# A change to a kernel

A Trainium2 kernel in raw Bass. Each change is traced through the code before it is run; then its result is given, and at the end why.

## The inputs

From the reference program:

~~~python
kernel_name = 'mk_gnn_ffn_d1_gnn_r8_7a2eb6'
~~~

The reference program's inputs, by name, type and shape:

~~~text
x: float32 [1250, 1024]
src: int32 [40000]
dst: int32 [40000]
L0_gnn_W_self0: float32 [1024, 1024]
L0_gnn_W_neigh0: float32 [1024, 1024]
L0_gnn_b0: float32 [1024]
L0_gnn_W_self1: float32 [1024, 1024]
L0_gnn_W_neigh1: float32 [1024, 1024]
L0_gnn_b1: float32 [1024]
L0_ffn_rw1: float32 [1024, 1024]
L0_ffn_rb1: float32 [1024]
L0_ffn_rw2: float32 [1024, 8]
L0_ffn_rb2: float32 [8]
L0_ffn_ew1: float32 [8, 1024, 256]
L0_ffn_eb1: float32 [8, 256]
L0_ffn_ew2: float32 [8, 256, 1024]
L0_ffn_eb2: float32 [8, 1024]
~~~

## The kernel

This version passes the check below. Parts that the changes do not touch are left out, as marked.

~~~python
from contextlib import ExitStack
import concourse.bass as bass
from concourse import mybir
F32 = mybir.dt.float32
F32R = mybir.dt.float32r
BF16 = mybir.dt.bfloat16
F16 = mybir.dt.float16
I32 = mybir.dt.int32
U16 = mybir.dt.uint16
ALU = mybir.AluOpType
ACT = mybir.ActivationFunctionType
AX = mybir.AxisListType
ds = bass.ds
N = 1250
D = 1024
P = 125
NT = N // P
# ... lines 18 to 22 left out
NW = N // W
# ... lines 24 to 29 left out
PAIR = 2
# ... lines 31 to 39 left out
SLOT = (0, 1, 2, 3, 0, 1, 2, 3, 4, 0)
SLOTS_ROW = 5
NX = 8
HID = 256
AHEAD = 4
TOP = 2
M = 256
NS = (TOP * N + NX * (M - 1)) // M
SUB = M // 128
# ... lines 49 to 57 left out
def by_rows(e, dst, src, done):
    for a, b in ((0, 112), (112, P)):
        e.dma_start(dst[a:b], src[a:b]).then_inc(done, 16)
def skewed(e, n, head, tail):
    pipeline(e, n, (0, head), (1, tail))
def build(nc, I, out):
    ctx = ExitStack()
    with ctx:
# ... lines 66 to 68 left out
        def sem(name):
            return ctx.enter_context(nc.semaphore(name))
        top = nc.sbuf_base + (-nc.sbuf_base) % 32
        R_H, R_A, R_ACC, R_SLAB, R_WORK = (top + x for x in (0, 80000, 130016, 155040, 179616))
        R_CONST = R_WORK + 25344
        class Region:
            def __init__(self, at):
                self.at = at
            def __call__(self, name, shape, dt):
                t = nc.alloc_sbuf_tensor_at(name, shape, dt, offset=self.at)
# ... lines 79 to 81 left out
                self.at += size + (-size) % 32
                return t
        C = Region(R_CONST)
        ident = C("ident", [128, 128], F32)
        ones = C("ones", [128, 128], F32)
        bias = C("bias", [128, 3, KT], F32)
        ones_r = C("ones_r", [P, 128], F32R)
        rw2 = C("rw2", [128, KT, NX], F32)
        mv = C("mv", [P, 2, 2], F32)
# ... lines 91 to 97 stand in the diff
        zero = C("zero", [128, 1], F32)
        dinv_c = C("dinv_c", [P, NT], F32)
        assert C.at <= R_CONST + 3072
# ... lines 101 to 105 left out
        S = Region(R_WORK)
# ... lines 107 to 124 left out
        assert S.at <= R_CONST
        S = Region(R_ACC)
# ... lines 127 to 130 left out
        S = Region(R_SLAB + 12288)
        d_rows = S("d_rows", [80, 4, P], I32)
        s_rows = S("s_rows", [80, 4, P], I32)
        S = Region(R_SLAB + 20480)
        d_rowf = S("d_rowf", [80, 4, P], F32)
        s_rowf = S("s_rowf", [80, 4, P], F32)
        S = Region(R_CONST + 3072)
        tabj = S("tabj", [1, FAST], I32)
        tabc = S("tabc", [1, FAST], I32)
        L = Region(R_ACC)
        xn = L("xn", [P, 2, D], F32)
        xin = L("xin", [P, AHEAD, D], F32)
        L = Region(R_SLAB)
# ... lines 144 to 146 left out
        L = Region(R_WORK)
# ... lines 148 to 152 left out
        L = Region(R_ACC)
        layer_out = L("layer_out", [128, N], F32)
        L = Region(R_ACC)
# ... lines 156 to 159 left out
        L = Region(R_H)
# ... lines 161 to 163 left out
        n1_at = [L.at, R_SLAB + 2688]
        n1_raw, n1_hi, n1_lo = [], [], []
        for name, at in zip(("wn", "ws"), n1_at):
            L = Region(at)
            n1_hi.append(L(f"{name}_hi", [128, KT, TW], F32R))
            n1_raw.append(Region(L.at)(f"{name}_raw", [128, KT, TW], F32))
            n1_lo.append(L(f"{name}_lo", [128, KT, TW], F32R))
            assert L.at <= (R_A, R_WORK)[name == "ws"]
        L = Region(n1_at[0] + 8 * KT * TW)
        b1t = L("b1t", [P, TW], F32)
        assert L.at <= R_A
        L = Region(R_ACC)
        z_hi = L("z_hi", [P, NT, TW], F32R)
        s_rows1 = L("s_rows1", [P, NT, TW], F32)
        assert L.at <= n1_at[1]
        L = Region(R_WORK)
# ... lines 180 to 182 left out
        rstd2 = L("rstd2", [P, NT, 4], F32)
        rwp = L("rwp", [128, KT, 2 * NX], F32R)
        assert L.at <= R_CONST
        L = Region(n1_at[1])
# ... lines 187 to 189 left out
        rw_at = [L.at, R_WORK]
        rw_raw, rw_hi, rw_lo = [], [], []
        for u, at in enumerate(rw_at):
            L = Region(at)
            rw_hi.append(L(f"rw_hi{u}", [128, KT, 128], F32R))
            rw_raw.append(Region(L.at)(f"rw_raw{u}", [128, KT, 128], F32))
            rw_lo.append(L(f"rw_lo{u}", [128, KT, 128], F32R))
        assert L.at <= R_WORK + 4 * NT * TW
        L = Region(R_A)
        hidden = L("hidden", [128, 2, N], F32)
        base = L("base", [P, 2, D], F32)
        hd_hi = L("hd_hi", [128, 2, N], F32R)
        hd_lo = L("hd_lo", [128, 2, N], F32R)
        lg16 = L("lg16", [2 * NX, N], F32)
        assert L.at <= R_ACC
        S = Region(R_CONST + 3072)
        rb2b = S("rb2b", [P, NX], F32)
        eb1c = S("eb1c", [128, NX * HK], F32)
        ids_i = S("ids_i", [128, NS * SUB], I32)
        to_i = S("to_i", [128, NS * SUB], I32)
        padi = S("padi", [128, NS * SUB], I32)
        padf = S("padf", [128, NS * SUB], F32)
        tok_of = S("tok_of", [128, NS * SUB], F32)
        slot_w = S("slot_w", [128, NS * SUB], F32)
        step_x = S("step_x", [1, NS], I32)
        w3 = S("w3", [P, 3, TOP * NT], BF16)
        parts3 = S("parts3", [128, 3 * NS * SUB], F32)
        S = Region(R_ACC + 33824)
        toki = S("toki", [P, TOP, NT, 2], I32)
        tok16 = S("tok16", [P, TOP, NT, 2], F16)
        seqi = S("seqi", [P, 128], I32)
        seqh = S("seqh", [P, 128], F16)
        codei = S("codei", [P, NX], I32)
        code = S("code", [P, NX], F32)
        stepi = S("stepi", [1, NS], I32)
# ... lines 225 to 230 stand in the diff
        coded = S("coded", [P, NT, NX], F32)
        best = S("best", [P, NT], F32)
        rest = S("rest", [P, NT, NX], F32)
# ... lines 234 to 239 stand in the diff
        cum = S("cum", [P, NT, NX], F32)
        chosen = S("chosen", [P, TOP, NT, NX], F32)
        slotf = S("slotf", [P, TOP, NT], F32)
        weight = S("weight", [P, TOP, NT], F32)
        share = S("share", [P, NT], F32)
        block_ = S("block_", [P, TOP, NT], F32)
        block2 = S("block2", [P, TOP * NT, 2], F16)
        slot2 = S("slot2", [P, TOP * NT, 2], F16)
        step_past = S("step_past", [1, NS, NX - 1], F32)
        step_f = S("step_f", [1, NS], F32)
        block_hot = S("block_hot", [P, TOP * NT, NS * SUB], F16)
        block_tok = S("block_tok", [P, TOP * NT, NS * SUB], F16)
        place_hot = S("place_hot", [P, TOP * NT, 128], F16)
        assert S.at <= R_WORK
        S = Region(R_WORK + 8800)
        place_b = S("place_b", [P, TOP * NT, 128], BF16)
        block_w = S("block_w", [P, TOP * NT, 3, NS * SUB], BF16)
        assert S.at <= R_WORK + 21888
        S = Region(R_H)
# ... lines 259 to 264 left out
        x_rows = S("x_rows", [128, 2, SUB, D], F32)
        xt_hi = S("xt_hi", [128, 2, KT, M], F32R)
        eb2_all = S("eb2_all", [128, NX, D], F32)
        assert S.at <= R_ACC + 33824
        xt_lo = S("xt_lo", [128, 2, KT, M], F32R)
        hid_lo = Region(S.at)("hid_lo", [128, 2, HK, M], F32R)
        hid = S("hid", [128, 2, HK, M], F32)
        hid_hi = S("hid_hi", [128, 2, HK, M], F32R)
        assert S.at <= R_WORK + 8800
        o_rows = S("o_rows", [128, 2, SUB, D], F32)
        assert S.at <= R_CONST
        ps = ctx.enter_context(nc.psum_tensor("ps", [128, 8, 512], F32))
        y_d = nc.dram_tensor("y_d", (KT, 2, P, NT, 128), F32, kind="Internal").ap()
        self_d = nc.dram_tensor("self_d", (KT, 128, N), F32, kind="Internal").ap()
        x2_d = nc.dram_tensor("x2_d", (N, D), F32, kind="Internal").ap()
        t_d = nc.dram_tensor("t_d", (N, D), F32, kind="Internal").ap()
        s_id = sem("s_id")
# ... lines 282 to 289 left out
        def _(e):
            e.memset(zero[:], 0.0).then_inc(s_id, 1)
            e.memset(ident[:], 0.0).then_inc(s_id, 1)
            e.wait_ge(s_id, 2)
            e.affine_select(out=ident[:], in_=ident[:], compare_op=ALU.not_equal, fill=1.0, base=0,
# ... lines 295 to 305 stand in the diff
            for b, name in ((0, "L0_gnn_b0"), (2, "L0_ffn_rb1")):
                e.dma_start(bias[:, b, :], I[name].rearrange("(k p) -> p k", p=128),
                            allow_slow_non_contiguous=True).then_inc(s_small[3 + b // 2], 16)
# ... lines 309 to 315 left out
        def _(e):
# ... lines 317 to 321 left out
            e.wait_ge(s_id, 1)
            e.activation(adj[:].rearrange("p t n -> p (t n)"), zero[0:P, :].to_broadcast([P, NT * N]), ACT.Copy).then_inc(s_az, 1)
        @on("gpsimd")
        def _(e):
            e.memset(d_next[:], 1 << 20).then_inc(s_ones, 1)
            e.iota(seq_i[:], [[1, KW]], base=0, channel_multiplier=0).then_inc(s_iota, 1)
            e.iota(step_i[:], [[1, FAST]], base=0, channel_multiplier=0).then_inc(s_iota, 1)
            e.iota(edge_i[:], [[1, 1]], base=0, channel_multiplier=W).then_inc(s_iota, 1)
# ... lines 330 to 334 left out
            e.affine_select(out=earlier[:], in_=earlier[:], compare_op=ALU.is_gt, fill=0.0, base=0,
                            pattern=[[1, NW]], channel_multiplier=-1).then_inc(s_iota, 1)
            e.affine_select(out=differ[:], in_=ident[0:NW, 0:NW], compare_op=ALU.not_equal, fill=-1.0, base=-1,
                            pattern=[[1, NW]], channel_multiplier=-1).then_inc(s_iota, 1)
        @on("vector")
        def _(e):
# ... lines 341 to 345 left out
            def link(ins):
                n[0] += 1
                ins.then_inc(s_tb, 1)
                e.wait_ge(s_tb, n[0])
            def rounded(out, in_, d):
                link(e.tensor_scalar(out, in_, 1.0 / d, 0.5 / d - 0.5, ALU.mult, ALU.add))
# ... lines 352 to 365 left out
            link(e.tensor_scalar(runs, runs, 1.0 / G, 0.5 - 0.5 / G, ALU.mult, ALU.add))
# ... lines 367 to 371 left out
            link(e.scalar_tensor_tensor(out=scol[:, 0:NCH], in0=key[:, 0:NCH], scalar=-float(P), in1=scol[:, 0:NCH],
                                        op0=ALU.mult, op1=ALU.add))
            link(e.scalar_tensor_tensor(out=key[:, 0:NCH], in0=key[:, 0:NCH], scalar=float(W), in1=dcol[:],
                                        op0=ALU.mult, op1=ALU.add))
            rounded(part[:], dcol[:], W)
            link(e.scalar_tensor_tensor(out=key[:, 0:NCH], in0=part[:], scalar=float(SPAN - W), in1=key[:, 0:NCH],
                                        op0=ALU.mult, op1=ALU.add))
            e.wait_ge(s_etp, 4)
            link(e.tensor_copy(first_, ps[0:NW, 4, 0:1]))
            link(e.scalar_tensor_tensor(out=o, in0=first_, scalar=-float(G), in1=c0, op0=ALU.mult, op1=ALU.add))
# ... lines 382 to 385 left out
            link(e.tensor_scalar(past_d[:], past[:], dd, None, ALU.mult))
            e.sem_inc(s_ecast, 1)
            e.wait_ge(s_seq, 48)
            link(e.tensor_tensor(junk[:], d_seq[:], d_next[:], ALU.is_gt))
# ... lines 390 to 392 left out
            link(e.tensor_scalar(window[:], ps[0:P, 5, 0:FAST], -float(SPAN), float(SPAN), ALU.mult, ALU.add))
            link(e.tensor_scalar(tabj[:], ps[0:1, 5, 0:FAST], 1.0, None, ALU.subtract))
            e.wait_ge(s_etp, 7)
            link(e.tensor_scalar(col[0:1, 14:15], ps[0:1, 4, 16:17], 0.0, None, ALU.is_gt))
            link(e.tensor_copy(flagi[:, 0:1], col[0:1, 14:15]))
            link(e.tensor_scalar(col[0:1, 13:14], col[0:1, 14:15], float(NCH), None, ALU.mult))
            link(e.scalar_tensor_tensor(out=junk[0:1, 0:FAST], in0=step_n[0:1, :], scalar=float(G),
                                        in1=ps[0:1, 5, 256:256 + FAST], op0=ALU.mult, op1=ALU.add))
# ... lines 401 to 405 left out
        def _(e):
            e.wait_ge(s_id, 3)
            e.wait_ge(s_ones, 1)
            def turn(i, rows):
                e.wait_ge(s_ecast, i + 1)
                for t in range(4):
                    mm = e.transpose(ps[0:P, i, 80 * t:80 * t + 80], rows[:, t, :], ident[0:80, 0:80])
# ... lines 413 to 415 left out
            for bank, row in ((2, 0), (3, P - 1)):
                mm = e.matmul(ps[0:NW, bank, 0:NCH], ident[0:P, row:row + 1].to_broadcast([P, NW]), dcol[:],
# ... lines 418 to 426 left out
            for at, t in ((0, past), (256, past_d)):
                mm = e.matmul(ps[0:P, 5, at:at + FAST], ones[0:NW, 0:P], t[:], start=True, stop=True)
# ... lines 429 to 452 left out
        def layer_norm(tag, src, between):
# ... lines 454 to 485 left out
            def _(e):
# ... lines 487 to 498 left out
                def inverse(i, u):
# ... lines 500 to 502 left out
                    e.scalar_tensor_tensor(out=rstd[:, u, 2:3], in0=mv[:, u, 0:1], scalar=-1.0,
                                           in1=rstd[:, u, 1:2], op0=ALU.mult, op1=ALU.mult).then_inc(st, 1)
# ... lines 505 to 562 left out
        class Counts:
# ... lines 564 to 573 left out
            def place(self, e, n, b, c, base):
# ... lines 575 to 577 left out
                e.activation(key_now[:, b, :, :], twice(key), ACT.Identity, bias=base).then_inc(self.now, 1)
# ... lines 579 to 604 left out
        def unsorted(engine):
            @on(engine)
            def _(e):
# ... lines 608 to 612 left out
                base = col[:, 9:10]
                flag = e.value_load(flagi[0:1, 0:1], min_val=0, max_val=1)
                with e.If(flag):
                    with e.Fori(0, NW) as j:
                        n = j * ROUNDS
                        with e.Fori(0, ROUNDS // (2 * PAIR)) as r:
                            for b in range(0, 2 * PAIR, PAIR):
                                at = r * (2 * PAIR) + b
# ... lines 621 to 629 left out
                        if engine == "scalar":
                            wait_apart(e, any_order.now, n + ROUNDS)
                            e.activation(base, base, ACT.Identity, bias=col[:, 15:16]).then_inc(moved, 1)
# ... lines 633 to 639 left out
        for engine in ("scalar", "vector", "tensor"):
# ... lines 641 to 870 left out
        tile_of = lambda i: slice(i * P, (i + 1) * P)
# ... lines 872 to 891 left out
        def tile_high(e, n, k0=0, k1=KT):
            i, u = n % NT, n % 2
            e.activation(hs_hi[:, u, k0:k1, :], h1[:, k0:k1, tile_of(i)], ACT.Copy).then_inc(hs_h, 1)
# ... lines 895 to 914 left out
        def _(e):
# ... lines 916 to 918 left out
            def load(i):
                u = i % 2
                e.wait_ge(u_done, 3 * i + 3)
                for t, d in zip(held[1 - u], (y_d[ds(i, 1), 0], y_d[ds(i, 1), 1], self_d[ds(i, 1)])):
                    if t.dtype == F32R:
                        by_rows(e, t[:].bitcast(F32), d.rearrange("a p t n -> p (a t) n"), y_in[1 - u])
# ... lines 925 to 940 left out
        def _(e):
# ... lines 942 to 945 left out
            for i in range(KT - 1):
                u, q = i % 2, i // 2
                if i == 1:
                    e.wait_ge(u_done, 5)
                    for t in range(NT):
                        mm = e.matmul(ps[0:P, 7, t:t + 1], dinv_row[0:1, tile_of(t)], ones[0:1, 0:1], start=True, stop=True,
                                      skip_group_check=True)
# ... lines 953 to 956 left out
        def _(e):
            def total(n, banks, self_, between=lambda c: None):
                for c, (a, w) in enumerate(COLS):
# ... lines 960 to 962 left out
                    e.tensor_tensor(layer_out[:, a:a + w], ps[:, banks[c], 0:w], dinv_row[:, a:a + w], ALU.mult).then_inc(part_done, 1)
# ... lines 964 to 992 left out
        def _(e):
            def relu(n, k, between=lambda c: None):
                for c, (a, w) in enumerate(COLS):
# ... lines 996 to 1019 left out
        l2_v = sem("l2_v")
        l2_sq = sem("l2_sq")
        l2_sum = sem("l2_sum")
        row_in = [sem(f"row_in{r}") for r in range(SLOTS_ROW)]
        x3_st = [sem(f"x3_st{r}") for r in range(SLOTS_ROW)]
        b_in = [sem(f"b_in{u}") for u in range(2)]
        b_st = [sem(f"b_st{u}") for u in range(2)]
# ... lines 1027 to 1039 left out
        used = lambda j: SLOT[:j].count(SLOT[j])
        LAST = NT * (NQ - 1)
        @on("sync")
        def _(e):
            def residual_store(q, g):
# ... lines 1045 to 1047 left out
                by_rows(e, x2_view[:, t:t + n, a:a + w], s_rows1[:, t:t + n, 0:w], s_st[g])
# ... lines 1049 to 1065 left out
            def row_load(j):
                r = SLOT[j]
                if used(j):
                    e.wait_ge(x3_st[r], 32 * used(j))
                elif r >= 3:
                    e.wait_ge(s_agg, LAST + 4 * (r - 2) - (r == 3))
                by_rows(e, rowbuf[r][:, 0:LATER], x2_d[tile_of(j), 0:LATER], row_in[r])
            def slab_load(m):
                e.dma_start(rw_raw[m % 2][:], rw1_view[:, :, 128 * m:128 * m + 128]).then_inc(r_in[m % 2], 16)
            def t_store(j):
                e.wait_ge(xr, j + 1)
                by_rows(e, t_d[tile_of(j), :], xn2[:, j % 2, :], t_st[j % 2])
            def third_store(j):
# ... lines 1079 to 1093 stand in the diff
            row_load(0)
            row_load(1)
            e.wait_ge(sn_full, LAST + NT)
            row_load(2)
            slab_load(0)
            for j in range(NT):
                if 0 < j < NT - 2:
                    row_load(j + 2)
                third_store(j)
                t_store(j)
# ... lines 1104 to 1120 stand in the diff
                    for r in range(SLOTS_ROW):
                        e.wait_ge(x3_st[r], 32 * SLOT.count(r))
                    e.dma_start(eb2_all[:], I["L0_ffn_eb2"].partition_broadcast(128)).then_inc(g_b2, 16)
        @on("gpsimd")
        def _(e):
            for q in range(NQ):
                w = THIRDS[q][1]
                e.wait_ge(b1_in, 16 * q + 16)
                for g, (t, n) in enumerate(GROUPS):
                    e.wait_ge(s_in[g], 32 * q + 32)
# ... lines 1131 to 1136 stand in the diff
            return h[:, 4 * g:4 * g + 4, tile_of(j)]
        @on("tensor")
        def _(e):
            big = e.value_load(flagi[0:1, 1:2], min_val=0, max_val=1)
            def rows(n, v, ks):
                u, w = n % 2, THIRDS[n // NT][1]
                for k in ks:
                    for p, (ht, wt) in enumerate(((hs_hi, n1_hi), (hs_hi, n1_lo), (hs_lo, n1_hi))):
# ... lines 1145 to 1171 left out
            def neighbours(n, parts, adj_):
# ... lines 1173 to 1179 left out
                for k in range(NT):
                    for p, z in enumerate(parts):
                        mm = e.matmul(ps[0:P, 2 + n % 2, 0:w], adj_[:, k, tile_of(j)], z[:, k, 0:w],
# ... lines 1183 to 1191 left out
            def turn(j):
                u = j % 2
                e.wait_ge(xr, j + 1)
                for g in range(2):
                    if j >= 2:
                        e.wait_ge(lo, 2 * j + g - 3)
                    for k in range(4):
                        mm = e.transpose(ps[:, 4 + 2 * u + g, k * P:k * P + P],
                                         xn2[:, u, 128 * (4 * g + k):128 * (4 * g + k + 1)], ident[0:P, 0:P])
# ... lines 1201 to 1214 left out
            def logits(i):
# ... lines 1216 to 1219 left out
                e.matmul(ps[0:2 * NX, 5 + c, 0:w], rwp[:, m, :], hd_hi[:, u, a:a + w], start=(m == 0), stop=False,
                         skip_group_check=True)
                e.matmul(ps[0:NX, 5 + c, 0:w], rwp[:, m, 0:NX], hd_lo[:, u, a:a + w], start=False, stop=(m == KT - 1),
# ... lines 1223 to 1230 stand in the diff
                    products(NT * q + i)
                if q < NQ - 1:
                    aggregated(range(NT * q, NT * q + NT))
# ... lines 1234 to 1264 left out
        def _(e):
            def deviation(j):
                u = j % 2
                e.wait_ge(l2_v, 3 * j + 1)
                e.activation(rstd2[:, j, 0:1], mv[:, u, 1:2], ACT.Sqrt, bias=epst[0:P, :]).then_inc(l2_sq, 1)
            def normal(j):
                u, r = j % 2, SLOT[j]
                e.wait_ge(l2_v, 3 * j + 3)
                e.wait_ge(row_in[r], 32 * used(j) + 32)
# ... lines 1274 to 1276 left out
                e.activation(xn2[:, u, :], rowbuf[r][:], ACT.Identity, bias=rstd2[:, j, 2:3],
                             scale=rstd2[:, j, 1:2]).then_inc(xr, 1)
# ... lines 1279 to 1303 left out
            def logits_out(c):
                a, w = COLS[c]
                wait_apart(e, r_log, CHUNKS - 2 + c)
                e.activation(lg16[:, a:a + w], ps[0:2 * NX, 5 + c, 0:w], ACT.Copy).then_inc(r_hh, 1)
# ... lines 1308 to 1348 left out
        def _(e):
# ... lines 1350 to 1353 left out
            def summed(n, cols):
# ... lines 1355 to 1358 left out
                e.scalar_tensor_tensor(out=cols, in0=ps[0:P, 2 + n % 2, 0:w], scalar=dinv_c[:, j:j + 1], in1=s_rows1[:, j, 0:w],
                                       op0=ALU.mult, op1=ALU.add).then_inc(s_agg, 1)
            def inverse(j):
                u = j % 2
                e.wait_ge(l2_sq, j + 1)
                e.reciprocal(rstd2[:, j, 1:2], rstd2[:, j, 0:1]).then_inc(l2_v, 1)
                e.wait_ge(l2_v, 3 * j + 2)
                e.scalar_tensor_tensor(out=rstd2[:, j, 2:3], in0=mv[:, u, 0:1], scalar=-1.0,
                                       in1=rstd2[:, j, 1:2], op0=ALU.mult, op1=ALU.mult).then_inc(l2_v, 1)
# ... lines 1368 to 1376 left out
            def hidden_low(i):
                m, c = divmod(i, 3)
                u = m % 2
                a, w = COLS[c]
# ... lines 1381 to 1391 stand in the diff
                for i in range(NT):
                    n = NT * q + i
                    e.wait_ge(z_h, n + 1)
# ... lines 1395 to 1402 left out
                for j in range(NT):
# ... lines 1404 to 1412 left out
                    if used(j):
                        e.wait_ge(x3_st[SLOT[j]], 32 * used(j))
                    cols = rowbuf[SLOT[j]][:, LATER:D]
# ... lines 1416 to 1418 left out
                    e.bn_aggr(mv[:, j % 2, :], stats2[:, j, :, :].rearrange("p a b -> p (a b)")).then_inc(l2_v, 1)
# ... lines 1420 to 1431 left out
            e.tensor_scalar(rstd2[:, :, 3:4], rstd2[:, :, 1:2], 1.0, None, ALU.add).then_inc(l2_v, 1)
            e.wait_ge(l2_v, 3 * NT + 1)
            for m in range(KT):
                if m > 0:
                    hidden_low(3 * m)
                if m + 1 < KT:
# ... lines 1438 to 1446 stand in the diff
                e.wait_ge(b_st[u], 32 * (NT // 2))
        g_c = sem("g_c")
        g_v = sem("g_v")
        g_ls = sem("g_ls")
        g_act = sem("g_act")
        g_dve = sem("g_dve")
        g_pe = sem("g_pe")
        g_x = sem("g_x")
# ... lines 1455 to 1460 stand in the diff
        def _(e):
            e.dma_start(rb2b[:], I["L0_ffn_rb2"].partition_broadcast(P)).then_inc(g_eb, 16)
            e.dma_start(eb1c[:], I["L0_ffn_eb1"].rearrange("e (k p) -> p (e k)", p=128),
                        allow_slow_non_contiguous=True).then_inc(g_eb, 16)
        @on("gpsimd")
        def _(e):
# ... lines 1467 to 1469 left out
            e.memset(belowm[:], float(M)).then_inc(g_c, 1)
            e.memset(before[:], 1.0).then_inc(g_c, 1)
            e.memset(all_b[:], 1.0).then_inc(g_c, 1)
            e.iota(toki[:], [[0, TOP], [P, NT], [0, 2]], base=1, channel_multiplier=1).then_inc(g_c, 1)
            e.iota(seqi[:], [[1, 128]], base=0, channel_multiplier=0).then_inc(g_c, 1)
            e.iota(padi[:], [[0, NS], [128, SUB]], base=N + 1, channel_multiplier=1).then_inc(g_c, 1)
            e.iota(codei[:], [[-1, NX]], base=NX, channel_multiplier=0).then_inc(g_c, 1)
            e.iota(stepi[:], [[M, NS]], base=0, channel_multiplier=0).then_inc(g_c, 1)
            e.wait_ge(g_c, 8)
            e.affine_select(out=belowm[:], in_=belowm[:], compare_op=ALU.is_gt, fill=0.0, base=0,
                            pattern=[[1, NX], [-1, NX]], channel_multiplier=0).then_inc(g_c, 1)
            e.affine_select(out=before[:], in_=before[:], compare_op=ALU.is_gt, fill=0.0, base=0,
                            pattern=[[1, P]], channel_multiplier=-1).then_inc(g_c, 1)
            e.tensor_copy(tok16[:], toki[:]).then_inc(g_c, 1)
            e.tensor_copy(seqh[:], seqi[:]).then_inc(g_c, 1)
            e.tensor_copy(padf[:], padi[:]).then_inc(g_c, 1)
            e.tensor_copy(code[:], codei[:]).then_inc(g_c, 1)
# ... lines 1487 to 1492 stand in the diff
            def link(ins):
# ... lines 1494 to 1504 stand in the diff
                link(e.tensor_tensor(coded[:], coded[:], over(code[:], NT), ALU.mult))
                link(e.tensor_reduce(best[:], coded[:], AX.X, ALU.max))
            first_of(0, logit[:])
            link(e.tensor_tensor(sel[:, 0], coded[:], each(best[:]), ALU.is_equal))
            link(e.scalar_tensor_tensor(out=rest[:], in0=sel[:, 0], scalar=-3.0e38, in1=logit[:], op0=ALU.mult, op1=ALU.add))
            first_of(1, rest[:])
# ... lines 1511 to 1521 stand in the diff
            link(e.tensor_reduce(slotf[:], chosen[:], AX.X, ALU.add))
            flat = lambda t: t[:].rearrange("p c t -> p (c t)")
            twice = lambda t: flat(t).rearrange("p (i a) -> p i a", a=1).to_broadcast([P, ALLC, 2])
            link(e.tensor_scalar(block_[:], slotf[:], 1.0 / 128, 0.5 / 128 - 0.5, ALU.mult, ALU.add))
            link(e.tensor_scalar(block2[:], twice(block_), ROUND, ROUND, ALU.add, ALU.subtract))
            link(e.scalar_tensor_tensor(out=slot2[:], in0=block2[:], scalar=-128.0, in1=twice(slotf), op0=ALU.mult, op1=ALU.add))
            pairs = lambda t, w, i=ALLC: t.rearrange("p i (a x) -> p i a x", a=1).to_broadcast([P, i, w // 2, 2])
            row = lambda w, i=ALLC: seqh[:, 0:w].rearrange("p (i v x) -> p i v x", i=1, x=2).to_broadcast([P, i, w // 2, 2])
            wide = lambda t: t.rearrange("p i (v x) -> p i v x", x=2)
            link(e.tensor_tensor(wide(block_hot[:]), row(NB_), pairs(block2[:], NB_), ALU.is_equal))
            e.tensor_tensor(wide(block_tok[:]), wide(block_hot[:]),
                            pairs(tok16[:].rearrange("p c t x -> p (c t) x"), NB_), ALU.mult).then_inc(g_dve, 1)
            fst = first[0:1, 1:NX].rearrange("p (a n) -> p a n", a=1).to_broadcast([1, NS, NX - 1])
            link(e.tensor_tensor(step_past[:], fst, stepm[:].rearrange("p (n a) -> p n a", a=1).to_broadcast([1, NS, NX - 1]), ALU.is_le))
            link(e.tensor_reduce(step_f[:], step_past[:], AX.X, ALU.add))
            e.tensor_copy(step_x[:], step_f[:]).then_inc(g_x, 1)
            for c in range(TOP):
# ... lines 1539 to 1545 stand in the diff
                                        op0=ALU.is_equal, op1=ALU.mult))
            e.scalar_tensor_tensor(out=to_i[:], in0=tok_of[:], scalar=-1.0, in1=padf[:],
                                   op0=ALU.add, op1=ALU.add).then_inc(g_to, 1)
            e.wait_ge(g_act, 1)
            link(e.tensor_tensor(chosen[:], sel[:], both(less), ALU.mult))
# ... lines 1551 to 1553 left out
            link(e.tensor_tensor(weight[:], weight[:], share[:].rearrange("p (c t) -> p c t", c=1).to_broadcast([P, TOP, NT]), ALU.mult))
            for i in range(3):
                link(e.tensor_copy(w3[:, i, :], flat(weight)))
                if i < 2:
                    link(e.tensor_tensor(flat(weight), flat(weight), w3[:, i, :], ALU.subtract))
# ... lines 1559 to 1597 stand in the diff
                              start=(i == 0), stop=(i == ALLC - 1))
            mm.then_inc(g_pe, 1)
        m_win = [[sem(f"m_win{w}{u}") for u in range(2)] for w in range(2)]
# ... lines 1601 to 1604 left out
        m_xin = [[sem(f"m_xin{u}{b}") for b in range(SUB)] for u in range(2)]
# ... lines 1606 to 1614 left out
        m_st = [[sem(f"m_st{u}{b}") for b in range(SUB)] for u in range(2)]
        NB = SUB * 2
# ... lines 1617 to 1624 left out
        def _(e):
            gated(e)
            for w in range(2):
                e.sem_inc(m_wlo[w], 2)
# ... lines 1629 to 1634 stand in the diff
        @on("gpsimd")
        def _(e):
            gated(e)
            e.wait_ge(g_ok, 1)
            e.sem_inc(m_tx, 8)
            def scatter(s, u, q):
                for b in range(SUB):
# ... lines 1642 to 1644 left out
                for b in range(SUB):
                    wait_apart(e, m_out, NB * s + 2 * b + 2 + 2 * NB)
                    e.indirect_dma_start(out=out[:, :], out_offset=bass.IndirectOffsetOnAxis(ap=to_i[:, s * SUB + b:s * SUB + b + 1], axis=0),
                                         in_=o_rows[:, u, b, :], in_offset=None,
                                         compute_op=ALU.add).then_inc(m_st[u][b], 16)
            def head(s, u, q):
                wait_apart(e, m_tx, 4 * s + 4)
                for b in range(SUB):
                    e.indirect_dma_start(out=x_rows[:, u, b, :], out_offset=None, in_=t_d[:, :],
                                         in_offset=bass.IndirectOffsetOnAxis(ap=ids_i[:, s * SUB + b:s * SUB + b + 1], axis=0)).then_inc(m_xin[u][b], 16)
            e.sem_inc(m_kept, 1)
            for t in range(NS + LATE):
                if t == LATE:
                    e.wait_ge(g_to, 1)
# ... lines 1659 to 1663 left out
        def _(e):
# ... lines 1665 to 1669 left out
            def turn(s, u, q, groups=range(4)):
                if groups[0] == 0:
                    for b in range(SUB):
                        e.wait_ge(m_xin[u][b], 16 * q + 16)
                for g in groups:
                    e.wait_ge(m_xlo, 4 * s + g + 1)
                    for k in range(2):
                        for b in range(SUB):
                            mm = e.transpose(ps[:, g % 2, k * M + 128 * b:k * M + 128 * b + 128],
                                             x_rows[:, u, b, 128 * (2 * g + k):128 * (2 * g + k + 1)], ident[:])
                    mm.then_inc(m_tx, 1)
            def head(s, u, q):
                e.wait_ge(m_wlo[0], s + 3)
                e.wait_ge(m_xlo, 4 * s + 4 + 2)
                for j in range(HK):
                    e.wait_ge(m_h, HK * s + j + 1)
                    n = 0
                    for k in range(KT):
                        for wt, xt in ((w1_hi, xt_hi), (w1_hi, xt_lo), (w1_lo, xt_hi)):
                            n += 1
                            mm = e.matmul(ps[:, 2 + j, 0:M], wt[:, u, k, 128 * j:128 * j + 128], xt[:, u, k, :],
# ... lines 1691 to 1694 left out
            def tail(s, u, q):
                e.wait_ge(m_hlo, s + 1)
                e.wait_ge(m_wlo[1], s + 3)
                for b in range(SUB):
# ... lines 1699 to 1714 left out
        def _(e):
# ... lines 1716 to 1729 left out
            def head(s, u, q):
                x = e.value_load(step_x[0:1, ds(s, 1)], min_val=0, max_val=NX - 1)
                for j in range(HK):
                    wait_apart(e, m_g1, HK * s + j + 1 + 4)
                    e.activation(hid[:, u, j, :], ps[:, 2 + j, 0:M], ACT.Silu, bias=eb1c[:, ds(x * HK + j, 1)]).then_inc(m_h, 1)
# ... lines 1735 to 1742 left out
            def shift(s, u, q):
                x = e.value_load(step_x[0:1, ds(s, 1)], min_val=0, max_val=NX - 1)
                e.wait_ge(m_kept, s + 1)
                for b in range(SUB):
                    e.activation(o_rows[:, u, b, :], eb2_all[:, ds(x, 1), :].rearrange("p a n -> p (a n)"), ACT.Copy,
                                 scale=slot_w[:, ds(s * SUB + b, 1)]).then_inc(m_eb, 1)
# ... lines 1749 to 1751 left out
            e.wait_ge(g_to, 2)
# ... lines 1753 to 1755 left out
        def _(e):
# ... lines 1757 to 1772 left out
            def tail(s, u, q):
                for b in range(SUB):
                    e.wait_ge(m_eb, SUB * s + b + 1)
                    for half in range(2):
                        e.wait_ge(m_g2, NB * s + 2 * b + half + 1 + 2 * NB)
                        cols = o_rows[:, u, b, 512 * half:512 * half + 512]
                        e.scalar_tensor_tensor(out=cols, in0=ps[:, 4 + 2 * b + half, :], scalar=slot_w[:, ds(s * SUB + b, 1)],
# ... lines 1780 to 1785 stand in the diff
            for u in range(2):
                for b in range(SUB):
                    e.wait_ge(m_st[u][b], 16 * ((NS + 1 - u) // 2))
# ... lines 1789 to 1800 left out
def kernel(**inputs):
# ... lines 1802 to 1813 left out
    out = nc.dram_tensor("out_0", (N + 128 * SUB, D), F32, kind="ExternalOutput").ap()
# ... lines 1815 to 1817 left out
~~~

## The check

Each version is built for the chip and then run in the instruction-level simulator with its race detector on. The run must end, and the outputs must be finite and agree with the reference within bounds. A version can fail by a data race, a semaphore race, a deadlock, NaN or inf, wrong values, a read of memory that it has not written, or a refusal by the build. The simulator fills memory that was never written with NaN and refuses most reads of bytes that still belong to an earlier tile.

## Change 1, to the kernel above

~~~diff
--- before.py
+++ after.py
@@ -91,7 +91,6 @@
         stats = C("stats", [P, 2, 2, 6], F32)
         rstd = C("rstd", [P, 2, 4], F32)
         epst = C("epst", [128, 1], F32)
-        sum16 = C("sum16", [2 * NX, NX], F32)
         logit = C("logit", [P, NT, NX], F32)
         flagi = C("flagi", [1, 8], I32)
         deg_max = C("deg_max", [1, 8], F32)
@@ -225,6 +224,10 @@
         stepm = S("stepm", [1, NS], F32)
         before = S("before", [P, P], F32)
         before_b = S("before_b", [P, P], BF16)
+        same = S("same", [NT * NX, NX], F32)
+        same_b = S("same_b", [NT * NX, NX], BF16)
+        later = S("later", [NT * NX, NT, NX], F32)
+        later_b = S("later_b", [NT * NX, NT * NX], BF16)
         all_b = S("all_b", [P, P], BF16)
         belowm = S("belowm", [P, NX, NX], F32)
         peak = S("peak", [P, TOP, NT], F32)
@@ -234,6 +237,7 @@
         sel = S("sel", [P, TOP, NT, NX], BF16)
         less = S("less", [P, NT, NX], F32)
         steps = S("steps", [P, NX], F32)
+        counts = S("counts", [NT * NX, P], BF16)
         below = S("below", [P, NX, NX], F32)
         assert S.at <= rw_at[0]
         first = S("first", [P, NX], F32)
@@ -295,11 +299,6 @@
                             pattern=[[-1, 128]], channel_multiplier=1).then_inc(s_id, 1)
             e.memset(ones[:], 1.0).then_inc(s_ones, 1)
             e.memset(epst[:], EPS).then_inc(s_ones, 1)
-            e.memset(sum16[:], 0.0).then_inc(s_id, 1)
-            for part_, at in enumerate((0, -NX)):
-                e.wait_ge(s_id, 4 + part_)
-                e.affine_select(out=sum16[:], in_=sum16[:], compare_op=ALU.not_equal, fill=1.0, base=at,
-                                pattern=[[-1, NX]], channel_multiplier=1).then_inc(s_id, 1)
         @on("sync")
         def _(e):
             e.dma_start(s_rows[:], I["src"].rearrange("(t p n) -> p t n", p=80, n=P)).then_inc(s_small[1], 16)
@@ -1079,15 +1078,6 @@
                 r = SLOT[j]
                 e.wait_ge(s_agg, LAST + j + 1)
                 by_rows(e, x2_d[tile_of(j), LATER:D], rowbuf[r][:, LATER:D], x3_st[r])
-            def base_load(j):
-                u = j % 2
-                e.wait_ge(x3_st[SLOT[j]], 32 * used(j) + 32)
-                if j >= 2:
-                    e.wait_ge(b_st[u], 32 * (j // 2))
-                by_rows(e, base[:, u, :], x2_d[tile_of(j), :], b_in[u])
-            def base_store(j):
-                e.wait_ge(l2_sum, j + 1)
-                by_rows(e, out[tile_of(j), :], base[:, j % 2, :], b_st[j % 2])
             e.dma_start(rw2[:], I["L0_ffn_rw2"].rearrange("(k p) n -> p k n", p=128)).then_inc(s_small[2], 16)
             for g in range(3):
                 e.wait_ge(s_st[g], 32 * (NQ - 1))
@@ -1104,17 +1094,9 @@
                 if j == NT - 2:
                     e.wait_ge(a_full, LAST + NT)
                     slab_load(1)
-            base_load(0)
-            base_load(1)
             for m in range(2, KT):
                 e.wait_ge(r_full, 3 * (m - 2) + 3)
                 slab_load(m)
-                if 2 * m - 4 < NT:
-                    for j in (2 * m - 4, 2 * m - 3):
-                        base_store(j)
-                    for j in (2 * m - 2, 2 * m - 1):
-                        if j < NT:
-                            base_load(j)
                 if m == KT - 1:
                     for u in range(2):
                         e.wait_ge(t_st[u], 32 * (NT // 2))
@@ -1131,6 +1113,25 @@
                     cols = s_rows1[:, t:t + n, 0:w]
                     e.tensor_tensor(cols, cols, b1t[:, 0:w].rearrange("p (a n) -> p a n", a=1).to_broadcast([P, n, w]),
                                     ALU.add).then_inc(s_x, 1)
+            def base_load(j):
+                u = j % 2
+                e.wait_ge(x3_st[SLOT[j]], 32 * used(j) + 32)
+                if j >= 2:
+                    e.wait_ge(b_st[u], 32 * (j // 2))
+                by_rows(e, base[:, u, :], x2_d[tile_of(j), :], b_in[u])
+            def based(j):
+                u = j % 2
+                e.wait_ge(b_in[u], 32 * (j // 2) + 32)
+                e.tensor_scalar(base[:, u, :], base[:, u, :], rstd2[:, j, 3:4], rstd2[:, j, 2:3],
+                                ALU.mult, ALU.add).then_inc(l2_sum, 1)
+                e.wait_ge(l2_sum, j + 1)
+                by_rows(e, out[tile_of(j), :], base[:, u, :], b_st[u])
+            e.wait_ge(l2_v, 3 * NT + 1)
+            base_load(0)
+            for j in range(NT):
+                if j + 1 < NT:
+                    base_load(j + 1)
+                based(j)
         def turn_bank(u, g):
             return ps[:, 4 + 2 * u + g, 0:4 * P].rearrange("p (k n) -> p k n", k=4)
         def turned_part(h, j, g):
@@ -1223,8 +1224,7 @@
                          skip_group_check=True).then_inc(r_log, 1)
             def turned_logits(t0, t1):
                 for t in range(t0, t1):
-                    mm = e.matmul(ps[0:P, 0, NX * t:NX * t + NX], lg16[:, tile_of(t)], sum16[:], start=True, stop=True,
-                                  skip_group_check=True)
+                    mm = e.transpose(ps[0:P, 0, 2 * NX * t:2 * NX * t + 2 * NX], lg16[:, tile_of(t)], ident[0:2 * NX, 0:2 * NX])
                 return mm
             for q in range(NQ):
                 for i in range(NT):
@@ -1381,11 +1381,6 @@
                 e.wait_ge(r_hh, i + 1)
                 e.tensor_tensor(hd_lo[:, u, a:a + w], hidden[:, u, a:a + w], hd_hi[:, u, a:a + w].bitcast(F32),
                                 ALU.subtract).then_inc(r_hl, 1)
-            def based(j):
-                u = j % 2
-                e.wait_ge(b_in[u], 32 * (j // 2) + 32)
-                e.tensor_scalar(base[:, u, :], base[:, u, :], rstd2[:, j, 3:4], rstd2[:, j, 2:3],
-                                ALU.mult, ALU.add).then_inc(l2_sum, 1)
             e.wait_ge(s_dc, 2)
             for q in range(NQ):
                 w = THIRDS[q][1]
@@ -1438,9 +1433,6 @@
                     slab_low_r(m + 1)
                 hidden_low(3 * m + 1)
                 hidden_low(3 * m + 2)
-                if 1 <= m <= NT // 2:
-                    based(2 * m - 2)
-                    based(2 * m - 1)
             e.wait_ge(r_log, CHUNKS + 1)
         def base_stored(e):
             for u in range(2):
@@ -1455,6 +1447,7 @@
         g_ok = sem("g_ok")
         g_eb = sem("g_eb")
         g_to = sem("g_to")
+        g_sl = sem("g_sl")
         NB_ = NS * SUB
         ALLC = TOP * NT
         @on("sync")
@@ -1487,6 +1480,17 @@
             e.tensor_copy(stepm[:], stepi[:]).then_inc(g_c, 1)
             e.wait_ge(g_c, 15)
             e.tensor_copy(before_b[:], before[:]).then_inc(g_c, 1)
+            e.memset(same[:], 0.0).then_inc(g_c, 1)
+            for t in range(NT):
+                e.wait_ge(g_c, 17 + t)
+                e.affine_select(out=same[:], in_=same[:], compare_op=ALU.not_equal, fill=1.0, base=-NX * t,
+                                pattern=[[-1, NX]], channel_multiplier=1).then_inc(g_c, 1)
+            e.wait_ge(g_c, 17 + NT)
+            e.tensor_copy(same_b[:], same[:]).then_inc(g_c, 1)
+            e.affine_select(out=later[:], in_=same[:].rearrange("p (t n) -> p t n", t=1).to_broadcast([NT * NX, NT, NX]),
+                            compare_op=ALU.is_gt, fill=0.0, base=0, pattern=[[NX, NT], [0, NX]], channel_multiplier=-1).then_inc(g_c, 1)
+            e.wait_ge(g_c, 19 + NT)
+            e.tensor_copy(later_b[:], later[:].rearrange("p t n -> p (t n)")).then_inc(g_c, 1)
         @on("vector")
         def _(e):
             n = [0]
@@ -1494,11 +1498,13 @@
                 n[0] += 1
                 ins.then_inc(g_v, 1)
                 e.wait_ge(g_v, n[0])
-            e.wait_ge(g_c, 16)
+            e.wait_ge(g_c, 20 + NT)
             e.wait_ge(g_eb, 32)
             over = lambda ap, t: ap.rearrange("p (a n) -> p a n", a=1).to_broadcast([P, t, NX])
             each = lambda ap: ap.rearrange("p (t a) -> p t a", a=1).to_broadcast([P, NT, NX])
-            link(e.tensor_tensor(logit[:], ps[0:P, 0, 0:NT * NX].rearrange("p (t n) -> p t n", n=NX), over(rb2b[:], NT), ALU.add))
+            halves = ps[0:P, 0, 0:2 * NT * NX].rearrange("p (t a n) -> p t a n", a=2, n=NX)
+            link(e.tensor_tensor(logit[:], halves[:, :, 0, :], over(rb2b[:], NT), ALU.add))
+            link(e.tensor_tensor(logit[:], halves[:, :, 1, :], logit[:], ALU.add))
             def first_of(c, values):
                 link(e.tensor_reduce(peak[:, c, :], values, AX.X, ALU.max))
                 link(e.tensor_tensor(coded[:], values, each(peak[:, c, :]), ALU.is_equal))
@@ -1511,11 +1517,13 @@
             e.tensor_tensor(sel[:, 1], coded[:], each(best[:]), ALU.is_equal).then_inc(g_dve, 1)
             e.tensor_tensor(less[:], logit[:], each(peak[:, 0, :]), ALU.subtract).then_inc(g_ls, 1)
             e.wait_ge(g_pe, 1)
-            link(e.tensor_scalar(steps[:], ps[0:P, 1, 0:NX], 1.0 / M, 0.5 - 0.5 / M, ALU.mult, ALU.add))
+            e.tensor_copy(counts[:], ps[0:NT * NX, 1, 0:P]).then_inc(g_dve, 1)
+            e.wait_ge(g_pe, 2)
+            link(e.tensor_scalar(steps[:], ps[0:P, 2, 0:NX], 1.0 / M, 0.5 - 0.5 / M, ALU.mult, ALU.add))
             link(e.tensor_scalar(steps[:], steps[:], ROUND, ROUND, ALU.add, ALU.subtract))
             link(e.tensor_tensor(below[:], belowm[:], over(steps[:], NX), ALU.mult))
             link(e.tensor_reduce(first[:], below[:], AX.X, ALU.add))
-            e.wait_ge(g_pe, 2)
+            e.wait_ge(g_pe, 3)
             link(e.tensor_tensor(cum[:], ps[0:P, 7, 0:NT * NX].rearrange("p (t n) -> p t n", n=NX), over(first[:], NT), ALU.add))
             both = lambda t: t[:].rearrange("p (c t) n -> p c t n", c=1).to_broadcast([P, TOP, NT, NX])
             link(e.tensor_tensor(chosen[:], sel[:], both(cum), ALU.mult))
@@ -1539,7 +1547,7 @@
                 half = slice(c * NT, (c + 1) * NT)
                 e.tensor_tensor(wide(place_hot[:, half, :]), row(128, NT), pairs(slot2[:, half, :], 128, NT),
                                 ALU.is_equal).then_inc(g_dve, 1)
-            e.wait_ge(g_pe, 3)
+            e.wait_ge(g_pe, 4)
             e.tensor_scalar(ids_i[:], ps[:, 4, 0:NB_], 1.0, 0.0, ALU.subtract, ALU.max).then_inc(g_ok, 1)
             link(e.tensor_copy(tok_of[:], ps[:, 4, 0:NB_]))
             link(e.scalar_tensor_tensor(out=padf[:], in0=tok_of[:], scalar=0.0, in1=padf[:],
@@ -1559,39 +1567,32 @@
             for i in range(3):
                 e.tensor_tensor(block_w[:, :, i, :], block_hot[:],
                                 w3[:, i, :].rearrange("p (i a) -> p i a", a=1).to_broadcast([P, ALLC, NB_]), ALU.mult).then_inc(g_dve, 1)
-            e.wait_ge(g_pe, 4)
-            link(e.tensor_copy(parts3[:], ps[:, 6, 0:3 * NB_]))
-            link(e.tensor_tensor(slot_w[:], parts3[:, 2 * NB_:3 * NB_], parts3[:, NB_:2 * NB_], ALU.add))
-            e.tensor_tensor(slot_w[:], slot_w[:], parts3[:, 0:NB_], ALU.add).then_inc(g_to, 1)
         @on("scalar")
         def _(e):
             e.wait_ge(g_ls, 1)
             e.activation(less[:], less[:], ACT.Exp).then_inc(g_act, 1)
-            e.wait_ge(g_dve, 4)
+            e.wait_ge(g_dve, 5)
             e.activation(place_b[:], place_hot[:], ACT.Copy).then_inc(g_act, 1)
         @on("tensor")
         def _(e):
             e.wait_ge(g_dve, 1)
+            flat_sel = lambda c: sel[:, c].rearrange("p t n -> p (t n)")
             for c in range(TOP):
-                for t in range(NT):
-                    mm = e.matmul(ps[0:P, 1, 0:NX], all_b[:], sel[:, c, t, :], start=(c == 0 and t == 0), stop=True,
-                                  skip_group_check=True)
+                mm = e.matmul(ps[0:NT * NX, 1, 0:P], flat_sel(c), all_b[:], start=(c == 0), stop=(c == TOP - 1))
             mm.then_inc(g_pe, 1)
             for c in range(TOP):
-                e.matmul(ps[0:P, 7, 0:NT * NX], before_b[:], sel[:, c].rearrange("p t n -> p (t n)"), start=(c == 0), stop=True,
-                         skip_group_check=True)
-                for t in range(NT - 1):
-                    mm = e.matmul(ps[0:P, 7, NX * (t + 1):NT * NX].rearrange("p (t n) -> p t n", n=NX), all_b[:],
-                                  sel[:, c, t:t + 1, :].to_broadcast([P, NT - 1 - t, NX]), start=False, stop=True, skip_group_check=True)
-            mm.then_inc(g_pe, 1)
+                e.matmul(ps[0:P, 7, 0:NT * NX], before_b[:], flat_sel(c), start=(c == 0), stop=False)
             e.wait_ge(g_dve, 2)
+            e.matmul(ps[0:P, 2, 0:NX], counts[:], same_b[:], start=True, stop=True).then_inc(g_pe, 1)
+            e.matmul(ps[0:P, 7, 0:NT * NX], counts[:], later_b[:], start=False, stop=True).then_inc(g_pe, 1)
+            e.wait_ge(g_dve, 3)
             for i in range(ALLC):
                 if i % NT == 0:
-                    e.wait_ge(g_dve, 3 + i // NT)
+                    e.wait_ge(g_dve, 4 + i // NT)
                 mm = e.matmul(ps[:, 4, 0:NB_], place_hot[:, i, :], block_tok[:, i, :], start=(i == 0),
                               stop=(i == ALLC - 1))
             mm.then_inc(g_pe, 1)
-            e.wait_ge(g_dve, 7)
+            e.wait_ge(g_dve, 8)
             e.wait_ge(g_act, 2)
             for i in range(ALLC):
                 mm = e.matmul(ps[:, 6, 0:3 * NB_], place_b[:, i, :], block_w[:, i].rearrange("p a n -> p (a n)"),
@@ -1629,6 +1630,9 @@
             def head(s, u, q):
                 x = e.value_load(step_x[0:1, ds(s, 1)], min_val=0, max_val=NX - 1)
                 for w, (raw, view) in enumerate(((w1_raw, w1_view), (w2_raw, w2_view))):
+                    if s == 0 and w == 1:
+                        for b in range(SUB):
+                            e.wait_ge(m_xin[0][b], 16)
                     e.wait_ge(m_wlo[w], s + 1)
                     e.dma_start(raw[:, u], view[ds(x, 1)].rearrange("a p k n -> p (a k) n")).then_inc(m_win[w][u], 16)
             pipeline(e, NS, (0, head))
@@ -1780,6 +1784,12 @@
                                                in1=cols, op0=ALU.mult, op1=ALU.add).then_inc(m_out, 1)
             w(0, w1_raw, w1_hi, w1_lo, 0, 0, 0)
             rows(0, 0, 0)
+            e.wait_ge(g_pe, 5)
+            e.tensor_copy(parts3[:], ps[:, 6, 0:3 * NB_]).then_inc(g_sl, 1)
+            e.wait_ge(g_sl, 1)
+            e.tensor_tensor(slot_w[:], parts3[:, 2 * NB_:3 * NB_], parts3[:, NB_:2 * NB_], ALU.add).then_inc(g_sl, 1)
+            e.wait_ge(g_sl, 2)
+            e.tensor_tensor(slot_w[:], slot_w[:], parts3[:, 0:NB_], ALU.add).then_inc(g_to, 1)
             skewed(e, NS, head, tail)
         @on("sync")
         def _(e):
~~~

### Trace

1. Hunks in order.
- `sum16` leaves region C; its memset and two selects leave `s_id`.
- `same`, `same_b`, `later`, `later_b`, `counts` join the gate region.
- Sync loses `base_load`/`base_store`; gpsimd gains them and `based`, taken from vector (`base`, `b_in`, `b_st`, `l2_sum`).
- `turned_logits` becomes transposes, 16 columns per tile in bank 0.
- `g_sl` is added; gpsimd `g_c` grows to 20 + NT.
- Vector adds two logit halves, copies `counts`, and reads banks 1, 2, 7.
- `g_pe` and `g_dve` are renumbered.
- Tensor counts through bank 1, then `same_b`/`later_b`.
- Sync gains an `m_xin` wait at s = 0.
- The `parts3`/`slot_w` sums move behind `rows(0, 0, 0)`.

2. `s_id` now ends at 3 instead of 6. The printed tensor wait is `s_id, 3`, still met by the ident select. Any reader in left-out lines cannot be judged.

3. Space. NS = 4540 // 256 = 17, so NB_ = 34. The gate region starts at R_ACC + 33824, 15776 bytes below R_WORK. Rounded sizes through `before_b` sum to 2048; new tables add 32 + 32 + 320 + 160 = 544 (2592). `all_b`, `belowm`, `peak` give 3200; `coded`, `best`, `rest`, `sel`, `less`, `steps` give 4576; `counts` 4832; `below` 5088. `first` to `step_f` reach 7200; `block_hot`, `block_tok` 9952; `place_hot` 15072. That fits by 704 bytes. The inner `assert S.at <= rw_at[0]` depends on lines 187 to 189, left out; growth there is 800 bytes.

4. Base path on gpsimd. Could `base` be loaded over adjacency still being read? `e.wait_ge(l2_v, 3 * NT + 1)` is 31, reached only by the vector's last `rstd2` write, after all `summed` work. Closed. Are the first LATER columns of `x2_d` landed? Gpsimd waits only on `x3_st`, but sync issues each `third_store` after its `s_st` waits, so `x3_st` carries them.

5. Run the loop. j=0: loads 0 and 1, `b_in[0]` ≥ 32, scale, `l2_sum` ≥ 1, store. j=1: load 2 waits `b_st[0]` ≥ 32. j=9: `b_in[1]` ≥ 160, five loads of 32. The stores end at 160 each, which `base_stored` expects. The load into a slot always follows its store's full count, and the store follows the compute's semaphore. The Trainium skill says queue order alone does not order two DMAs; here semaphores do.

6. `rstd2` is now read by gpsimd while the vector runs on. Could `place_b` or `block_w` overwrite it? The vector enters the gate at `g_c` ≥ 30, whose increments follow gpsimd's last `l2_sum` wait. Ordered. On sync, the removed `l2_sum` waits guarded `eb2_all` as a side effect; `r_full` at m = 7 (18) needs tensor work that needs every `xr`, and the `t_st` and `x3_st` waits stay.

7. `g_c` by hand: 16 at `before_b`, 17 at the memset, 18 to 27 for ten selects (each waits 17 + t), 28 `same_b`, 29 `later`, 30 `later_b`. `20 + NT` = 30 matches. `same[p, n]` is 1 where p % 8 = n: p − 8t − n = 0. `later` keeps 8t − p > 0; with p = 8t' + n' that is t > t'. Both right, and every partition 0..79 is written.

8. Logits. `ps[0:P, 0, 16t:16t+16]` receives the turned 16 rows; the last ends at column 160. `halves[:, :, 0]` plus bias, then `halves[:, :, 1]`, equals the former `sum16` product. Each add has one PSUM input, legal for the vector engine. Transposes clearing bits do no harm, since nothing accumulates in bank 0.

9. Counting. `ps[0:80, 1, 0:125]` holds the per-tile count in every column, at most 125, exact in bf16. `counts` × `same_b` gives totals; `later_b` adds earlier tiles to bank 7, whose group is start at c=0, then start=False. The intervening start is in bank 2, and the Trainium skill confines the clearing to the output's own bank, so bank 7's partial sum stays.

10. Semaphore renumbering. `g_pe`: counts 1, totals 2, prefix 3, places 4, weights 5. `g_dve`: sel 1, counts 2, block_tok 3, place_hot 4 and 5, block_w 6 to 8. Tensor waits 1, 2, 3, 4/5, 8; scalar waits 5; vector waits 1, 2, 3, 4, 5. All agree. Does a cycle appear? `counts` needs only `g_pe` 1, which the tensor raises before its wait for 2.

11. Banks. The vector copies bank 1 while the tensor writes bank 7, and reads bank 2 while the tensor writes bank 7. No shared bank. Bank 2's next writer is the expert `head`, after the tensor's `g_dve` ≥ 8, later than the linked `steps` read.

12. Moved `parts3`. Could `rows(0, 0, 0)` write `xt_lo` over gate tables still being read? `xt_lo` starts at the gate region. The vector's row work follows tensor turns, which come in tensor order after waits for `g_dve` 8 and `g_act` 2; the `place_hot` product finished at `g_pe` 4. The late product reads `place_b`/`block_w` under `o_rows`, first overwritten by scalar `shift` after `g_to` ≥ 2, which now follows `g_pe` 5. `parts3` and `slot_w` lie beyond R_CONST.

13. Bank 6 is rewritten by the expert `tail` at b=1, half=0. That waits for `m_hlo` ≥ 1; the line raising it is left out, though hidden lows presumably come from the vector's `head` inside `skewed`, after `parts3`.

14. Deadlock question: scalar waits `g_to` 2, now raised after the vector's `w(0…)` and `rows(0…)`, which need scalar's high parts. The wait stands after lines 1749 to 1751, left out, ahead of the lines holding scalar's pipeline, a place that fits the mirrored priming calls. No printed line makes a cycle.

15. The sync wait `m_xin[0][b]` ≥ 16 is fed by the s=0 gather, which needs `g_ok` and `m_tx` ≥ 4 (preset 8), not the second weight load. The s=2 gather follows turn 0, so counts do not mix.

16. Weighing: no fault stands on the printed lines. The riskiest new access is the late bank 6 read with `slot_w`, closed by `g_pe` 5 before it and `g_to` 2 after it. Residual risk lies in unseen lines: the scalar priming order, the `rw_at[0]` assert, an `s_id` reader. The forecast is a pass.

Verdict before the run: it passes the check (chance of passing: 82 in 100).

### Result

The version passed the check. It also gave the right result on a Trainium2 chip.

## Why change 1 passed

A near version failed with a data race:

~~~text
RaceCondition: Single-core race (core 0)
WRITE(base_138) without proper synchronization with prior op READ(adj_65) which is PE instruction #4137, but this WRITE is only synchronized with PE instructions through #4131. The current op is SDMA packets on SWDGE queue 0 (qPoolDynamic) engines 0,1,2,3,4,5,6,7,8,9,10,11,12,13,14,15 (#0 on engine 0).
Prior Instruction I-19762 :  PE Matmult out=[dt.float32@ps_set+1536:[[4096, 125], [1, 340]]] in=[dt.float32r@z_lo_121_set+684:[[3420, 125], [1, 340]], dt.float32r@adj_65_set+2625:[[12500, 125], [1, 125]]] start_tensor_calc=False stop_tensor_calc=False tile_size=(128, 128) tile_position=(0, 0) 
[cut]
~~~

From that version to this one:

~~~diff
--- before.py
+++ after.py
@@ -1127,6 +1127,6 @@
                 e.wait_ge(l2_sum, j + 1)
                 by_rows(e, out[tile_of(j), :], base[:, u, :], b_st[u])
+            e.wait_ge(l2_v, 3 * NT + 1)
             base_load(0)
-            e.wait_ge(l2_v, 3 * NT + 1)
             for j in range(NT):
                 if j + 1 < NT:
~~~

The easiest place to break is the first `base_load` after its move to gpsimd. The message shows that `base` shares bytes with `adj`, which PE still reads for the last third. The line that keeps it right is `e.wait_ge(l2_v, 3 * NT + 1)`, placed before `base_load(0)`. With NT = 10 it waits for 31: three increments per tile, then the final `rstd2` write. The vector reaches that after its `summed` work for every tile, hence after PE's adjacency products.

The near version had `base_load(0)` first. Its only wait was `x3_st[SLOT[0]]` at 32, the store of tile 0's columns, which covers tile 0's products alone. The message fits. The PE output at element 1536 is bank 3, and `adj` offset 2625 = 2 × 1250 + 125, that is k = 2 of tile 1. PE was ordered only through #4131 and the reader is #4137. The writer is a DMA on qPoolDynamic, as gpsimd issues.

Before the change, sync issued `base_load(0)` after its loop of `third_store(j)`, whose waits reach `LAST + 10`, so program order on that queue protected it. The rule, that an overwrite of bytes that another engine reads needs a wait covering the last reader, comes from the code and the message.

The trace in hindsight. The forecast was right. Step 4 decided it: the wait for 31 stands before the first load, and that is the very line the near version misplaced. The closing step named the late bank 6 read as riskiest, while the near run failed at the place step 4 had closed. The sums recount: 15776 − 15072 = 704 bytes, 544 + 256 = 800, `g_c` 30, `b_in` 160.

Step 13 rested on a guess ("presumably") about the left-out line raising `m_hlo`. Step 14 rested on left-out scalar lines, step 3 on the unseen `rw_at[0]`, step 2 on unseen `s_id` readers, and step 12 partly on the left-out `rows`. The pass settles these doubts for the simulator; the chip run gave the right result.

To carry over. When a load into reused memory moves to another engine's queue, find which waits its old place in program order supplied, and check that a wait before the first load, not only before the loop, covers the last reader of the old tenant.
